# A change to a kernel

A Trainium2 kernel in Tile. Each change is traced through the code before it is run; then its result is given, and at the end why.

## The inputs

From the reference program:

~~~python
kernel_name = 'mk_adj_preln_d2_adj_256_2c36fb'
~~~

The reference program's inputs, by name, type and shape:

~~~text
x: float32 [16, 1024, 256]
adj: int32 [16, 1024, 1024]
L0_gnn_gamma1: float32 [256]
L0_gnn_beta1: float32 [256]
L0_gnn_gamma2: float32 [256]
L0_gnn_beta2: float32 [256]
L0_gnn_W1: float32 [256, 1024]
L0_gnn_b1: float32 [1024]
L0_gnn_W2: float32 [1024, 256]
L0_gnn_b2: float32 [256]
L1_gnn_W: float32 [256, 256]
L1_gnn_a_1: float32 [256, 1]
L1_gnn_a_2: float32 [256, 1]
L1_gnn_a_12: float32 [256, 256]
L1_gnn_W_1: float32 [256, 256]
L1_gnn_W_2: float32 [256, 256]
~~~

## The kernel

This version passes the check below. Parts that the changes do not touch are left out, as marked.

~~~python
import math
from contextlib import ExitStack
import concourse.bass as bass
import concourse.tile as tile
from concourse import mybir
from concourse.masks import make_identity
from concourse._compat import with_exitstack
F32 = mybir.dt.float32
BF16 = mybir.dt.bfloat16
FP8 = mybir.dt.float8e5
I32 = mybir.dt.int32
AF = mybir.ActivationFunctionType
ALU = mybir.AluOpType
P = 128
EPS = 1e-5
NEG = -(2.0**53)
NEG8 = -57344.0
SHIFT = 32.0
DEN_MIN = 1.0e-24
DEN_MAX = 1.0e36
ALPHA = 0.2
@with_exitstack
# ... lines 23 to 42 left out
):
    nc = tc.nc
    B, N, D = x.shape
    DFF = W1.shape[1]
    H, HD = 8, D // 8
    SLOT = 64
    NT = N // P
    NPAIR = H // 2
    DC = D // P
    FC = DFF // P
    QW = 512
    NQH = N // QW
    TPH = QW // P
    SCALE = 1.0 / math.sqrt(HD)
    const = ctx.enter_context(tc.tile_pool(name="const", bufs=1))
    xp = ctx.enter_context(tc.tile_pool(name="xp", bufs=2))
    adjp = ctx.enter_context(tc.tile_pool(name="adjp", bufs=2))
    mqp = ctx.enter_context(tc.tile_pool(name="mqp", bufs=NT + 2))
    mkp = ctx.enter_context(tc.tile_pool(name="mkp", bufs=NT))
    bigp = ctx.enter_context(tc.tile_pool(name="bigp", bufs=3))
    midp = ctx.enter_context(tc.tile_pool(name="midp", bufs=5))
    rowp = ctx.enter_context(tc.tile_pool(name="rowp", bufs=5))
    tmpp = ctx.enter_context(tc.tile_pool(name="tmpp", bufs=2))
    smallp = ctx.enter_context(tc.tile_pool(name="smallp", bufs=3))
    psc = ctx.enter_context(tc.tile_pool(name="psc", bufs=3, space=bass.MemoryType.PSUM))
    psm = ctx.enter_context(tc.tile_pool(name="psm", bufs=2, space=bass.MemoryType.PSUM))
    def sc_tile(name):
        return psc.tile([P, 2, QW], F32, tag="sc", name=name)
    def ps_tile(shape, name, dtype=F32):
        return psm.tile(shape, dtype, tag="ps", name=name)
    def load_x():
        xt = xp.tile([P, NT, D], F32, tag="x", name=f"x_{b}")
        nc.sync.dma_start(xt, x[bass.ds(bi, 1)].rearrange("o (t p) d -> p (o t) d", p=P))
        return xt
    def load_mask(t):
        a = adjp.tile([P, N], I32, tag="adj", name=f"adj_{b}_{t}")
        nc.sync.dma_start(a, adj[bass.ds(bi, 1), t * P : (t + 1) * P, :].rearrange("o p k -> p (o k)"))
        m = mqp.tile([P, N], BF16, tag="mq", name=f"mq_{b}_{t}")
        nc.vector.tensor_scalar(m, a, 0.0, NEG, op0=ALU.is_le, op1=ALU.mult)
        return m
    ident = const.tile([P, P], F32, name="ident")
    make_identity(nc, ident)
    identb = const.tile([P, P], BF16, name="identb")
    nc.vector.tensor_copy(identb, ident)
    mhalf = const.tile([P, NT], F32, name="mhalf")
    nc.gpsimd.memset(mhalf, -0.5)
    def broadcast_row(src, name):
        t = const.tile([P, D], F32, name=name)
        nc.scalar.dma_start(t, bass.AP(tensor=src.tensor, offset=src.offset, ap=[[0, P], [1, D]]))
        return t
    def columns(src, n, name):
        t = const.tile([P, n], F32, name=name)
        nc.scalar.dma_start(t, bass.AP(tensor=src.tensor, offset=src.offset, ap=[[1, P], [P, n]]))
        return t
    def weight(src, name):
        k, n = src.shape
        t = const.tile([P, k // P, n], F32, name=name)
        nc.scalar.dma_start(t, src.rearrange("(c p) n -> p c n", p=P))
        return t
    g1 = broadcast_row(gamma1, "g1")
    be1 = broadcast_row(beta1, "be1")
# ... lines 104 to 115 left out
    def norm_stats(src, nt, name):
        st = smallp.tile([P, nt, nc.vector.BN_STATS_DIM], F32, tag="st", name=f"st_{name}")
        mv = smallp.tile([P, nt, nc.vector.BN_AGGR_DIM], F32, tag="mv", name=f"mv_{name}")
        for t in range(nt):
            nc.vector.bn_stats(st[:, t, :], src[:, t, :])
            nc.vector.bn_aggr(mv[:, t, :], st[:, t, :])
        ve = smallp.tile([P, nt], F32, tag="ve", name=f"ve_{name}")
        nc.vector.tensor_scalar_add(ve, mv[:, :, 1], EPS)
        rs = smallp.tile([P, nt], F32, tag="rs", name=f"rs_{name}")
        nc.gpsimd.tensor_tensor(rs, ve, mhalf[:, :nt], op=ALU.pow)
        return mv, rs
    def normalize(dst, src, mv, rs, t):
        nc.vector.tensor_scalar(
            dst, src, mv[:, t, 0:1], rs[:, t : t + 1], op0=ALU.subtract, op1=ALU.mult
        )
    b = 0
    with tc.For_i(0, B, 1) as bi:
# ... lines 133 to 135 left out
        h = midp.tile([P, NT, D], F32, tag="mid", name=f"h_{b}")
# ... lines 137 to 139 left out
        va = bigp.tile([P, NT, H, SLOT], F32, tag="big", name=f"va_{b}")
# ... lines 141 to 143 left out
        kT = bigp.tile([P, NPAIR, N], F32, tag="big", name=f"kT_{b}")
        for t in range(NT):
            nrm = tmpp.tile([P, D], F32, tag="w1", bufs=4, name=f"nrm_{b}_{t}")
# ... lines 147 to 159 left out
        qT = bigp.tile([P, NPAIR, N], F32, tag="big", name=f"qT_{b}")
        for t in range(NT):
            mx = smallp.tile([P, H], F32, tag="mx", name=f"mx_{b}_{t}")
            for pr in range(NPAIR):
                sc = [sc_tile(f"s1_{b}_{t}_{pr}_{j}") for j in range(2)]
                for c in range(NQH):
                    for j in range(2):
                        r = j * SLOT
                        nc.tensor.matmul(
                            sc[j][:, c, :],
                            kT[r : r + HD, pr, t * P : (t + 1) * P],
                            kT[r : r + HD, pr, c * QW : (c + 1) * QW],
                            start=True,
                            stop=True,
                        )
                for j in range(2):
                    s = sc[j].rearrange("p c k -> p (c k)")
                    nc.vector.tensor_tensor_reduce(
# ... lines 178 to 182 left out
                        op0=ALU.add,
                        op1=ALU.max,
                        accum_out=mx[:, 2 * pr + j : 2 * pr + j + 1],
                    )
            bad = smallp.tile([P, H], F32, tag="bad", name=f"bad_{b}_{t}")
            nc.vector.tensor_scalar(bad, mx, 1.0e23, 0.0, op0=ALU.mult, op1=ALU.mult)
            qa = tmpp.tile([P, H, SLOT], F32, tag="w2", name=f"qa_{b}_{t}")
# ... lines 190 to 198 left out
        for kt in range(NT):
# ... lines 200 to 202 left out
            m = mkp.tile([P, N], BF16, tag="mk", name=f"mk_{b}_{kt}")
            nc.scalar.copy(m, pt.rearrange("p t q -> p (t q)"))
            mk.append(m)
        def scores(pr, qh, kt):
            sc = sc_tile(f"s2_{b}_{pr}_{qh}_{kt}")
            qs = slice(qh * QW, (qh + 1) * QW)
            for j in range(2):
                nc.tensor.matmul(sc[:, j, :], identb, mk[kt][:, qs], start=True, stop=False)
            for j in range(2):
                r = j * SLOT
                nc.tensor.matmul(
                    sc[:, j, :],
                    kT[r : r + HD + 1, pr, kt * P : (kt + 1) * P],
                    qT[r : r + HD + 1, pr, qs],
                    start=False,
                    stop=True,
                )
            e = rowp.tile([P, 2, QW], F32, tag="row", name=f"e_{b}_{pr}_{qh}_{kt}")
            nc.scalar.activation(e, sc, AF.Exp, scale=SCALE)
            return e
        o_ps = {}
        def weigh(pr, qh, kt, e):
            if kt == 0:
                o_ps[pr, qh] = ps_tile([P, QW], f"o_{b}_{pr}_{qh}")
            o = o_ps[pr, qh]
            for j in range(2):
                nc.tensor.matmul(
                    o[j * SLOT : (j + 1) * SLOT, :],
                    va[:, kt, 2 * pr + j, :],
                    e[:, j, :],
                    start=(kt == 0),
                    stop=(kt == NT - 1),
                )
            if kt < NT - 1:
                return
            os = tmpp.tile([P, QW], F32, tag="w2", name=f"os_{b}_{pr}_{qh}")
            nc.vector.tensor_copy(os, o)
            pt = ps_tile([P, TPH, 2, SLOT], f"pto_{b}_{pr}_{qh}")
            for t in range(TPH):
                nc.tensor.transpose(
                    pt[:, t].rearrange("p j s -> p (j s)"), os[:, t * P : (t + 1) * P], ident
                )
            rl = smallp.tile([P, TPH, 2], F32, tag="rl", name=f"rl_{b}_{pr}_{qh}")
            nc.vector.reciprocal(rl, pt[:, :, :, HD])
            ot = tmpp.tile([P, TPH, 2, HD], F32, tag="w1", bufs=4, name=f"ot_{b}_{pr}_{qh}")
            nc.vector.tensor_mul(
                ot, pt[:, :, :, :HD], rl.unsqueeze(3).to_broadcast([P, TPH, 2, HD])
            )
            hs = h[:, qh * TPH : (qh + 1) * TPH, pr * 2 * HD : (pr + 1) * 2 * HD]
            nc.gpsimd.tensor_add(hs, hs, ot.rearrange("p t j d -> p t (j d)"))
        units = [(pr, qh, kt) for pr in range(NPAIR) for qh in range(NQH) for kt in range(NT)]
        before = None
        for u in units:
            e = scores(*u)
            if before is not None:
                weigh(*before)
            before = (*u, e)
        weigh(*before)
        mv, rs = norm_stats(h, NT, f"c{b}")
        for qh in range(NQH):
            y = rowp.tile([P, TPH, D], F32, tag="row", name=f"y_{b}_{qh}")
            yT = midp.tile([P, DC, QW], F32, tag="mid", name=f"yT_{b}_{qh}")
# ... lines 265 to 281 left out
            hid = bigp.tile([P, FC, QW], F32, tag="big", name=f"hid_{b}_{qh}")
# ... lines 283 to 309 left out
        fT = midp.tile([P, DC, N], F32, tag="mid", name=f"fT_{b}")
        for qh in range(NQH):
            ft = rowp.tile([P, TPH, D], F32, tag="row", name=f"ft_{b}_{qh}")
# ... lines 313 to 321 left out
        hT = midp.tile([P, DC, N], F32, tag="mid", name=f"hT_{b}")
        tT = midp.tile([P, DC, N], F32, tag="mid", name=f"tT_{b}")
        def project(dst, wt, src, name, bias=None):
            for oc in range(DC):
                pp = sc_tile(f"{name}_{b}_{oc}")
# ... lines 327 to 335 left out
                pf = pp.rearrange("p c q -> p (c q)")
                if bias is None:
                    nc.scalar.copy(dst[:, oc, :], pf)
                else:
                    nc.vector.tensor_scalar_add(dst[:, oc, :], pf, bias[:, oc : oc + 1])
        project(hT, wl, fT, "phT")
# ... lines 342 to 352 left out
        ay = smallp.tile([P, NT], F32, tag="ay", name=f"ay_{b}")
        nc.vector.tensor_copy(ay, pay)
        gw = midp.tile([P, NT, D], F32, tag="mid", name=f"gw_{b}")
# ... lines 356 to 367 left out
        def logits(t):
# ... lines 369 to 378 left out
            e = rowp.tile([P, N], F32, tag="row", name=f"e1_{b}_{t}")
# ... lines 380 to 382 left out
            m1 = smallp.tile([P, 3], F32, tag="m1", name=f"m1_{b}_{t}")
            nc.vector.tensor_tensor_reduce(
                e, e, mq[t], 1.0, -3.0e38, op0=ALU.add, op1=ALU.max, accum_out=m1[:, 0:1]
            )
            nc.vector.scalar_tensor_tensor(e, e, ALPHA, e, op0=ALU.mult, op1=ALU.max)
            nc.vector.scalar_tensor_tensor(
                m1[:, 1:2], m1[:, 0:1], ALPHA, m1[:, 0:1], op0=ALU.mult, op1=ALU.max
            )
            nc.vector.tensor_scalar_mul(m1[:, 2:3], m1[:, 1:2], -1.0)
            l1 = smallp.tile([P, 2], F32, tag="l1", name=f"l1_{b}_{t}")
            nc.scalar.activation(e, e, AF.Exp, bias=m1[:, 2:3], accum_out=l1[:, 0:1])
            nc.vector.reciprocal(l1[:, 1:2], l1[:, 0:1])
            return e, l1
        def attend(t, e, l1):
            pt = sc_tile(f"ptp_{b}_{t}").rearrange("p c (k q) -> p (c k) q", q=P)
            for kt in range(NT):
                nc.tensor.transpose(pt[:, kt, :], e[:, kt * P : (kt + 1) * P], ident)
            pT = rowp.tile([P, NT, P], F32, tag="row", name=f"pT_{b}_{t}")
            nc.scalar.copy(pT[:, : NT // 2], pt[:, : NT // 2])
            nc.vector.tensor_copy(pT[:, NT // 2 :], pt[:, NT // 2 :])
            pf = ps_tile([P, D], f"pf_{b}_{t}")
            for dc in range(DC):
                nc.tensor.matmul(
                    pf,
                    fT[:, dc, t * P : (t + 1) * P],
                    wo1[:, dc, :],
                    start=(dc == 0),
                    stop=(dc == DC - 1),
                )
            z = tmpp.tile([P, D], F32, tag="w1", bufs=4, name=f"z_{b}_{t}")
            nc.scalar.copy(z, pf)
            pa = ps_tile([P, D], f"pa_{b}_{t}")
            for kt in range(NT):
                nc.tensor.matmul(
                    pa, pT[:, kt, :], gw[:, kt, :], start=(kt == 0), stop=(kt == NT - 1)
                )
            nc.vector.scalar_tensor_tensor(z, pa, l1[:, 1:2], z, op0=ALU.mult, op1=ALU.add)
            en = tmpp.tile([P, D], F32, tag="w1", bufs=4, name=f"en_{b}_{t}")
            nc.vector.tensor_scalar_min(en, z, 0.0)
            nc.scalar.activation(en, en, AF.Exp)
            nc.vector.tensor_scalar_add(en, en, -1.0)
            nc.vector.scalar_tensor_tensor(z, z, 0.0, en, op0=ALU.max, op1=ALU.add)
            nc.gpsimd.tensor_add(z, z, xt[:, t, :])
            nc.sync.dma_start(out[bass.ds(bi, 1), t * P : (t + 1) * P, :].rearrange("o p d -> p (o d)"), z)
        before = None
        for t in range(NT):
            e, l1 = logits(t)
            if before is not None:
                attend(*before)
            before = (t, e, l1)
        attend(*before)
@with_exitstack
def fast_path(
# ... lines 436 to 455 left out
):
    nc = tc.nc
    B, N, D = x.shape
    DFF = W1.shape[1]
    H, HD = 8, D // 8
    GH = 4
    NG = H // GH
    NT = N // P
    DC = D // P
    FC = DFF // P
    QW = 512
    NQH = N // QW
    TPH = QW // P
    CW = 256
    NCH = N // CW
    TPC = CW // P
    SCALE = 1.0 / math.sqrt(HD)
    pool = lambda name, bufs, **kw: ctx.enter_context(tc.tile_pool(name=name, bufs=bufs, **kw))
# ... lines 474 to 489 left out
    def ps_tile(shape, name, dtype=F32):
        return psm.tile(shape, dtype, tag="ps", name=name)
    quarters = [True]
    def matmul(out, lhsT, rhs, start=True, stop=True):
        if not quarters[0]:
            nc.tensor.matmul(out, lhsT, rhs, start=start, stop=stop)
            return
        for c in range(0, P, HD):
            nc.tensor.matmul(out[c : c + HD], lhsT[:, c : c + HD], rhs, start=start, stop=stop)
    def rows(src, b, t, cols=slice(None)):
        pair = src[b, t // 2 * 2 * P : (t // 2 + 1) * 2 * P, cols]
        return pair.rearrange("(p r) d -> p r d", r=2)[:, t % 2, :]
    def fetch_mask(b, t):
        halves = []
        for c in range(0, N, QW):
            a = adjp.tile([P, QW], I32, tag="adj", name=f"adj_{b}_{t}_{c}")
            nc.sync.dma_start(a, rows(adj, b, t, slice(c, c + QW)))
            halves.append(a)
        return b, t, halves
    def convert_mask(b, t, halves):
        m = mqp.tile([P, N], FP8, tag="mq", name=f"mq_{b}_{t}")
        for i, a in enumerate(halves):
            nc.vector.tensor_scalar(
                m[:, i * QW : (i + 1) * QW], a, 0.0, NEG8, op0=ALU.is_le, op1=ALU.mult, saturate=False
            )
        return m
    ident = const.tile([P, P], F32, name="ident")
    make_identity(nc, ident)
    ident8 = const.tile([P, P], FP8, name="ident8")
    nc.vector.tensor_copy(ident8, ident, saturate=False)
    ones = const.tile([P, HD], F32, name="ones")
    nc.gpsimd.memset(ones, 1.0)
    minus1 = const.tile([P, 1], F32, name="minus1")
    nc.gpsimd.memset(minus1, -1.0)
    mhalf = const.tile([P, NT], F32, name="mhalf")
    nc.gpsimd.memset(mhalf, -0.5)
    def broadcast_row(src, name):
        t = const.tile([P, D], F32, name=name)
        nc.scalar.dma_start(t, bass.AP(tensor=src.tensor, offset=src.offset, ap=[[0, P], [1, D]]))
        return t
    def columns(src, n, name):
        t = const.tile([P, n], F32, name=name)
        nc.scalar.dma_start(t, bass.AP(tensor=src.tensor, offset=src.offset, ap=[[1, P], [P, n]]))
        return t
    weights_to_load = []
    def weight(src, name, pad=0):
        k, n = src.shape
        t = const.tile([P, k // P, n + pad], F32, name=name)
        weights_to_load.append((t[:, :, :n], src))
        return t
    g1 = broadcast_row(gamma1, "g1")
    be1 = broadcast_row(beta1, "be1")
# ... lines 542 to 551 left out
    wm = const.tile([P, DC, D], F32, name="wm")
    w_a2 = const.tile([P, DC], F32, name="w_a2")
    shift = const.tile([P, 1], F32, name="shift")
    nc.gpsimd.memset(shift, -SHIFT)
    gw = const.tile([P, NT, D + 2], F32, name="gw")
    nc.gpsimd.memset(gw[:, :, D + 1 : D + 2], 1.0)
    dens = const.tile([P, B * NT], F32, name="dens")
    def setup():
        stage = midp.tile([P, 4, DC, D], F32, tag="mid", name="stage")
        wl, wa, wT, wb = (stage[:, i] for i in range(4))
        weights_to_load.extend([(wl, W), (wa, a_12)])
        for t, src in weights_to_load:
            nc.scalar.dma_start(t, src.rearrange("(c p) n -> p c n", p=P))
        yield
        for oc in range(DC):
            pt = ps_tile([P, DC, P], f"p_wT_{oc}")
            for ic in range(DC):
                nc.tensor.transpose(pt[:, ic, :], wl[:, ic, oc * P : (oc + 1) * P], ident)
            nc.scalar.copy(wT[:, oc, :], pt.rearrange("p c q -> p (c q)"))
        clock[0] += 0.5
        yield
        def product(dst, lhs, rhs, n, name):
            for oc in range(DC):
                pp = ps_tile([P, n], f"p_{name}_{oc}")
                for kc in range(DC):
                    matmul(
                        pp,
                        lhs[:, kc, oc * P : (oc + 1) * P],
                        rhs[:, kc, :n],
                        start=(kc == 0),
                        stop=(kc == DC - 1),
                    )
                nc.scalar.copy(dst[:, oc, :], pp)
        product(wb, wa, wT, D, "wb")
        clock[0] += 1.7
        yield
        product(wm, wT, wb, D, "wm")
        product(w_a2.unsqueeze(2), wT, a2c.unsqueeze(2), 1, "w_a2")
        product(wo2[:, :, D : D + 1], wT, a1c.unsqueeze(2), 1, "w_a1")
        nc.gpsimd.memset(wo2[:, :, D + 1 : D + 2], 0.0)
        clock[0] += 2.0
        yield
    def norm_stats(srcs, name):
        nt = len(srcs)
        st = smallp.tile([P, nt, nc.vector.BN_STATS_DIM], F32, tag="st", name=f"st_{name}")
        mv = smallp.tile([P, nt, nc.vector.BN_AGGR_DIM], F32, tag="mv", name=f"mv_{name}")
        for t in range(nt):
            nc.vector.bn_stats(st[:, t, :], srcs[t])
            nc.vector.bn_aggr(mv[:, t, :], st[:, t, :])
        ve = smallp.tile([P, nt], F32, tag="ve", name=f"ve_{name}")
        nc.vector.tensor_scalar_add(ve, mv[:, :, 1], EPS)
        rs = smallp.tile([P, nt], F32, tag="rs", name=f"rs_{name}")
        nc.gpsimd.tensor_tensor(rs, ve, mhalf[:, :nt], op=ALU.pow)
        return mv, rs
    def normalize(dst, src, mv, rs, t):
        nc.vector.tensor_scalar(
            dst, src, mv[:, t, 0:1], rs[:, t : t + 1], op0=ALU.subtract, op1=ALU.mult
        )
    clock = [0.0]
    deferred = []
    def defer(us, f):
        deferred.append((clock[0] + us, len(deferred), f))
        return clock[0] + us
    def run_deferred(until=0.0):
        while True:
            due = [d for d in deferred if d[0] <= max(until, clock[0])]
            if not due:
                return
            d = min(due, key=lambda d: d[:2])
            deferred.remove(d)
            d[2]()
    hs = {}
    def prologue(b, st):
        h = hs[b] = hp.tile([P, NT, D], F32, tag="h", name=f"h_{b}")
        va = st["va"] = vp.tile([P, NT, D], F32, tag="va", name=f"va_{b}")
        kT = st["kT"] = vp.tile([P, NG, N], F32, tag="kT", name=f"kT_{b}")
        stats = {}
        def load(i):
            ts = slice(i * TPC, (i + 1) * TPC)
            nc.sync.dma_start(
                h[:, ts, :], x[b, i * CW : (i + 1) * CW, :].rearrange("(p r) d -> p r d", r=TPC)
            )
        def measure(i, which):
            stats[which, i] = norm_stats(
                [h[:, i * TPC + j, :] for j in range(TPC)], f"{which}{b}_{i}"
            )
        def rectify(i):
            mv, rs = stats["a", i]
            nm = smallp.tile([P, TPC], F32, tag="nm", name=f"nm_{b}_{i}")
            nc.vector.scalar_tensor_tensor(
                nm, mv[:, :, 0], -1.0, rs, op0=ALU.mult, op1=ALU.mult
            )
            for j in range(TPC):
                t = i * TPC + j
                nc.scalar.activation(
                    h[:, t, :], h[:, t, :], AF.Relu, bias=nm[:, j : j + 1], scale=rs[:, j : j + 1]
                )
        def value(i):
            mv, rs = stats["b", i]
            for j in range(TPC):
                t = i * TPC + j
                nrm = tmpp.tile([P, D], F32, tag="w1", bufs=5, name=f"nrm_{b}_{t}")
                normalize(nrm, h[:, t, :], mv, rs, j)
                nc.gpsimd.tensor_mul(nrm, nrm, g1)
                nc.gpsimd.tensor_add(va[:, t, :], nrm, be1)
        def turn(i):
            clock[0] += 0.5
            pt = ps_tile([P, NG, CW], f"ptk_{b}_{i}")
            for g in range(NG):
                for j in range(TPC):
                    nc.tensor.transpose(
                        pt[:, g, j * P : (j + 1) * P], va[:, i * TPC + j, g * P : (g + 1) * P], ident
                    )
            nc.scalar.copy(kT[:, :, i * CW : (i + 1) * CW], pt)
        steps = [
            load,
            lambda i: measure(i, "a"),
            rectify,
            lambda i: measure(i, "b"),
            value,
            lambda i: turns.append((1, lambda: turn(i))),
        ]
        for k in range(NCH + len(steps) - 1):
            for n in reversed(range(len(steps))):
                if 0 <= k - n < NCH:
                    steps[n](k - n)
            yield
    def turn_masks(b, qh, st):
        ts = list(range(qh * TPH, (qh + 1) * TPH))
        raw = fetch_mask(b, ts[0])
        yield
        m = mkp.tile([P, NT // 2, QW, 2], FP8, tag="mk", name=f"mk_{b}_{qh}")
        st[qh] = m
        pairs = m.rearrange("p m q r -> p m (q r)").bitcast(BF16)
        mq = convert_mask(*raw)
        raw = fetch_mask(b, ts[1])
        for i in range(TPH):
            yield
            nc.sync.dma_start_transpose(pairs[:, :, i * P : (i + 1) * P], mq.bitcast(BF16))
            if i + 1 < TPH:
                mq = convert_mask(*raw)
            if i + 2 < TPH:
                raw = fetch_mask(b, ts[i + 2])
    turns = []
    open_sums = [0]
    def make_turns():
        room = 3 - open_sums[0] - bool(summed) if open_sums[0] else 100
        while turns and turns[0][0] <= room:
            n, f = turns.pop(0)
            room -= n
            f()
    scored, weighed, summed, totalled = [], [], [], []
    def total(b, qh, g, os, acc):
        den = ps_tile([P, QW], f"den_{b}_{g}_{qh}")
        for j in range(GH):
            nc.tensor.matmul(
                den[j * HD : (j + 1) * HD, :], ones, acc[j // 2][:, j % 2, :], start=True, stop=True
            )
        ds = tmpp.tile([P, QW], F32, tag="w2", bufs=3, name=f"ds_{b}_{g}_{qh}")
        nc.scalar.copy(ds, den)
        totalled.append((b, qh, g, ds, os))
    finished = {}
    def finish(b, qh, g, ds, os):
# ... lines 715 to 718 left out
        for n, c in (("ds", ds), ("os", os)):
            pt = ps_tile([P, TPH, P], f"pt{n}_{b}_{g}_{qh}")
            for t in range(TPH):
                nc.tensor.transpose(pt[:, t, :], c[:, t * P : (t + 1) * P], ident)
            pts.append(pt.rearrange("p t (j d) -> p t j d", d=HD))
        rl = smallp.tile([P, TPH, GH], F32, tag="rl", name=f"rl_{b}_{g}_{qh}")
        nc.vector.reciprocal(rl, pts[0][:, :, :, 0])
        ot = tmpp.tile([P, TPH, GH, HD], F32, tag="w2", bufs=3, name=f"ot_{b}_{g}_{qh}")
# ... lines 727 to 729 left out
    def attention(b, st):
        va, kT = st["va"], st["kT"]
        def scores(qh, g, kt):
            qs = slice(qh * QW, (qh + 1) * QW)
            sc = [
                psc.tile([P, 2, QW], F32, tag=f"sc{i}", name=f"s_{b}_{g}_{qh}_{kt}_{i}") for i in range(2)
            ]
            by_pe = b == 0
            if by_pe:
                for j in range(GH):
                    nc.tensor.matmul(
                        sc[j // 2][:, j % 2, :], ident8, st[qh][:, kt // 2, :, kt % 2], start=True, stop=False
                    )
                clock[0] += 0.9
            for j in range(GH):
                r = slice(j * HD, (j + 1) * HD)
                nc.tensor.matmul(
                    sc[j // 2][:, j % 2, :],
                    kT[r, g, kt * P : (kt + 1) * P],
                    kT[r, g, qs],
                    start=not by_pe,
                    stop=True,
                )
            mb = st[qh][:, kt // 2, :, kt % 2].unsqueeze(1).to_broadcast([P, 2, QW])
            es = []
            for i in range(2):
                if kt == 0:
                    e = accp.tile([P, 2, QW], F32, tag=f"acc{i}", name=f"acc_{b}_{g}_{qh}_{i}")
                else:
                    e = ep.tile([P, 2, QW], F32, tag="e", name=f"e_{b}_{g}_{qh}_{kt}_{i}")
                masked = sc[i]
                if not by_pe:
                    nc.vector.tensor_tensor(e, masked, mb, op=ALU.add)
                    masked = e
                nc.scalar.activation(e, masked, AF.Exp, scale=SCALE)
                es.append(e)
            return es
        acc = {}
        def weigh(qh, g, kt, es):
            if kt == 0:
                acc[g, qh] = pso.tile([P, QW], F32, tag="o", name=f"o_{b}_{g}_{qh}")
            o = acc[g, qh]
            for j in range(GH):
                nc.tensor.matmul(
                    o[j * HD : (j + 1) * HD, :],
                    va[:, kt, (g * GH + j) * HD : (g * GH + j + 1) * HD],
                    es[j // 2][:, j % 2, :],
                    start=(kt == 0),
                    stop=(kt == NT - 1),
                )
            if kt == NT - 1:
                c = tmpp.tile([P, QW], F32, tag="w2", bufs=3, name=f"os_{b}_{g}_{qh}")
                nc.vector.tensor_copy(c, o)
                weighed.append((b, qh, g, c, sums[g, qh]))
        sums = {}
        def add_up(qh, g, kt, es):
            if b == 0:
                for e, a, engine in zip(es, sums[g, qh], (nc.vector, nc.gpsimd)):
                    engine.tensor_add(a, a, e)
                return
            for e, a in zip(es, sums[g, qh]):
                nc.gpsimd.dma_start(a, e, accum_op=ALU.add)
        units = [(qh, g, kt) for qh in range(NQH) for g in range(NG) for kt in range(NT)]
        for u in units:
            make_turns()
            es = scores(*u)
            go_on()
            qh, g, kt = u
            if kt == 0:
                sums[g, qh] = es
            else:
                defer(1.5, lambda u=u, es=es: add_up(*u, es))
            scored.append((weigh, (*u, es)))
            yield
    def go_on():
        was_weighed, was_summed, was_totalled = weighed[:], summed[:], totalled[:]
        for l in (weighed, summed, totalled):
            l.clear()
        if scored:
            f, args = scored.pop()
            f(*args)
        summed.extend(was_weighed)
        for args in was_summed:
            total(*args)
        for args in was_totalled:
            turns.append((2, lambda args=args: finish(*args)))
        clock[0] += 2.0
    def close_attention():
        for _ in range(4):
            make_turns()
            go_on()
            yield
        make_turns()
        quarters[0] = False
    def prepare(b, st, c):
        h = hs[b]
        assert finished[b, c // 2] == NG
        ts = range(c * TPC, (c + 1) * TPC)
        mv, rs = norm_stats([h[:, t, :] for t in ts], f"c{b}_{c}")
        def apply():
            y = tmpp.tile([P, TPC, D], F32, tag="y", name=f"y_{b}_{c}")
            for i, t in enumerate(ts):
                normalize(y[:, i, :], h[:, t, :], mv, rs, i)
            st["y", c] = y, None
        st["y", c] = None, defer(5.0, apply)
    def rest(b, st, tail):
        h = hs[b]
        xt = []
        def load(c):
            for t in range(c * TPC, (c + 1) * TPC):
                xt.append(xbp.tile([P, D], F32, tag="xb", name=f"xb_{b}_{t}"))
                nc.sync.dma_start(xt[t], rows(x, b, t))
        def add_residuals(t):
            nc.gpsimd.tensor_add(h[:, t, :], h[:, t, :], b2r)
            nc.gpsimd.tensor_add(xt[t], xt[t], h[:, t, :])
        yT, turned = {}, set()
        def ask(turn, c):
            def f():
                clock[0] += 0.5
                turn(c)
                turned.add((turn, c))
            turns.append((1, f))
        def wait_for(turn, c):
            while (turn, c) not in turned:
                yield 0.0, None
        def turn(c):
            if st["y", c][1] is not None:
                run_deferred(st["y", c][1])
            y = st["y", c][0]
            for i in range(TPC):
                defer(4.0 * i + 2.0, lambda t=c * TPC + i: add_residuals(t))
            yT[c] = tmpp.tile([P, DC, CW], F32, tag="yT", name=f"yT_{b}_{c}")
            pt = ps_tile([P, DC, CW], f"pty_{b}_{c}")
            for dc in range(DC):
                for i in range(TPC):
                    nc.tensor.transpose(
                        pt[:, dc, i * P : (i + 1) * P], y[:, i, dc * P : (dc + 1) * P], ident
                    )
            for dc in range(DC):
                nc.vector.tensor_scalar(
                    yT[c][:, dc, :],
                    pt[:, dc, :],
                    g2[:, dc : dc + 1],
                    be2[:, dc : dc + 1],
                    op0=ALU.mult,
                    op1=ALU.add,
                )
        def expand(c):
            yield from wait_for(turn, c)
            hid = midp.tile([P, FC, CW], F32, tag="mid", name=f"hid_{b}_{c}")
            for f0 in range(0, FC, 2):
                ph = ps_tile([P, 2, CW], f"ph_{b}_{c}_{f0}")
                for i in range(2):
                    for dc in range(DC):
                        matmul(
                            ph[:, i, :],
                            w1[:, dc, (f0 + i) * P : (f0 + i + 1) * P],
                            yT[c][:, dc, :],
                            start=(dc == 0),
                            stop=(dc == DC - 1),
                        )
                nc.vector.tensor_tensor(
                    hid[:, f0 : f0 + 2, :],
                    ph,
                    b1c[:, f0 : f0 + 2].unsqueeze(2).to_broadcast([P, 2, CW]),
                    op=ALU.add,
                )
                yield 1.75, True
            return hid, defer(1.0, lambda: nc.scalar.activation(hid, hid, AF.Gelu))
        def contract(c, hid):
            hid, ready = hid
            run_deferred(ready)
            for i in range(TPC):
                t = c * TPC + i
                po = ps_tile([P, D], f"po_{b}_{t}")
                for f in range(FC):
# ... lines 906 to 912 left out
                    if f == FC // 2 - 1:
                        open_sums[0] = 1
                        yield 1.75, True
                        open_sums[0] = 0
                nc.vector.tensor_add(xt[t], po, xt[t])
                yield 1.75, True
        ft, ready1 = {}, {}
        def prepare1(c):
            mv, rs = norm_stats(xt[c * TPC : (c + 1) * TPC], f"d{b}_{c}")
            def apply():
                ft[c] = tmpp.tile([P, TPC, D], F32, tag="y", name=f"ft_{b}_{c}")
                for i in range(TPC):
                    normalize(ft[c][:, i, :], xt[c * TPC + i], mv, rs, i)
            ready1[c] = defer(5.0, apply)
        def turn1(c):
            run_deferred(ready1[c])
            fT = st["fT"]
            pt = ps_tile([P, DC, CW], f"ptf_{b}_{c}")
            for i in range(TPC):
                for dc in range(DC):
                    nc.tensor.transpose(
                        pt[:, dc, i * P : (i + 1) * P], ft[c][:, i, dc * P : (dc + 1) * P], ident
                    )
            nc.scalar.activation(fT[:, :, c * CW : (c + 1) * CW], pt, AF.Relu)
# ... lines 937 to 949 left out
        def values(t, fT):
            pg = ps_tile([P, D + 2], f"pg_{b}_{t}")
            for dc in range(DC):
                matmul(
                    pg,
                    fT[:, dc, t * P : (t + 1) * P],
                    wo2[:, dc, :],
                    start=(dc == 0),
                    stop=(dc == DC - 1),
                )
            (nc.vector.tensor_copy if t % 2 else nc.scalar.copy)(gw[:, t, : D + 1], pg[:, : D + 1])
        def weights(c, i):
            lg = ps_tile([P, 2, CW], f"lg_{b}_{c}_{i}")
            for j in range(2):
                for dc in range(DC):
                    matmul(
                        lg[:, j, :],
                        uT[:, dc, (2 * i + j) * P : (2 * i + j + 1) * P],
                        fT[:, dc, c * CW : (c + 1) * CW],
                        start=(dc == 0),
                        stop=(dc == DC - 1),
                    )
            e = lp1.tile([P, 2, CW], F32, tag="e1", name=f"e1_{b}_{c}_{i}")
            qs = slice(c % 2 * CW, (c % 2 + 1) * CW)
            for j in range(2):
                kt = 2 * i + j
                nc.vector.scalar_tensor_tensor(
                    e[:, j, :], lg[:, j, :], gw[:, kt, D : D + 1], st[c // 2][:, kt // 2, qs, kt % 2],
                    op0=ALU.add, op1=ALU.add,
                )
            nc.vector.scalar_tensor_tensor(e, e, ALPHA, e, op0=ALU.mult, op1=ALU.max)
            ready = defer(2.5, lambda: nc.scalar.activation(e, e, AF.Exp, bias=shift))
            return e, ready
        def own(t):
            z = tmpp.tile([P, D], F32, tag="w1", bufs=5, name=f"z_{b}_{t}")
            pf = ps_tile([P, D], f"pf_{b}_{t}")
            for dc in range(DC):
                matmul(
                    pf,
                    fT[:, dc, t * P : (t + 1) * P],
                    wo1[:, dc, :],
                    start=(dc == 0),
                    stop=(dc == DC - 1),
                )
            nc.scalar.activation(z, pf, AF.Identity, bias=minus1)
            return z
        def attend(t, es):
            run_deferred(max(ready for _, ready in es))
            z = own(t)
            yield 0.9, True
            pa = ps_tile([P, D + 2], f"pa_{b}_{t}")
            for kt in range(NT):
                matmul(
                    pa,
                    es[kt // 2][0][:, kt % 2, t % TPC * P : (t % TPC + 1) * P],
                    gw[:, kt, :],
                    start=(kt == 0),
                    stop=(kt == NT - 1),
                )
                if kt == NT // 2 - 1:
                    open_sums[0] = 1
                    yield 1.75, True
                    open_sums[0] = 0
            n = b * NT + t
            rl = smallp.tile([P, 1], F32, tag="l1", name=f"l1_{b}_{t}")
            nc.vector.tensor_copy(dens[:, n : n + 1], pa[:, D + 1 : D + 2])
            nc.vector.reciprocal(rl, dens[:, n : n + 1])
            nc.vector.scalar_tensor_tensor(z, pa[:, :D], rl, z, op0=ALU.mult, op1=ALU.add)
            en = tmpp.tile([P, D], F32, tag="w1", bufs=5, name=f"en_{b}_{t}")
            def store():
                nc.vector.scalar_tensor_tensor(en, en, 1.0, xt[t], op0=ALU.min, op1=ALU.add)
                nc.vector.scalar_tensor_tensor(z, z, -1.0, en, op0=ALU.max, op1=ALU.add)
                nc.sync.dma_start(rows(out, b, t), z)
            defer(1.0, lambda: nc.scalar.activation(en, z, AF.Exp, bias=ones[:, 0:1]))
            defer(6.0, store)
            yield 1.75, True
        load(0)
        ask(turn, 0)
        load(1)
        hid = {0: (yield from expand(0))}
        ask(turn, 1)
        yield from tail()
        while finished.get((b, 1), 0) < NG:
            yield 0.0, None
        prepare(b, st, 2)
        load(2)
        hid[1] = yield from expand(1)
        ask(turn, 2)
        prepare(b, st, 3)
        yield from contract(0, hid[0])
        load(3)
        hid[2] = yield from expand(2)
        ask(turn, 3)
        prepare1(0)
        yield from contract(1, hid[1])
        hid[3] = yield from expand(3)
        prepare1(1)
        fT = st["fT"] = midp.tile([P, DC, N], F32, tag="mid", name=f"fT_{b}")
        ask(turn1, 0)
        yield from contract(2, hid[2])
        prepare1(2)
        ask(turn1, 1)
        yield from contract(3, hid[3])
        uT = midp.tile([P, DC, N], F32, tag="mid", name=f"uT_{b}")
        prepare1(3)
        ask(turn1, 2)
        t = 0
        for qh in range(NQH):
            for oc in range(DC):
                for c in range(2 * qh, 2 * qh + 2):
                    yield from wait_for(turn1, c)
                project(qh, oc, fT, uT)
                yield 1.75, True
                for _ in range(2):
                    values(t, fT)
                    t += 1
                    yield 0.9, t % 2 == 0
                if qh == 0 and oc == 0:
                    ask(turn1, 3)
        before = None
        for c in range(NCH):
            es = []
            for i in range(NT // 2):
                es.append(weights(c, i))
                yield 1.75, True
                if before is not None and i == 1:
                    for t in range(TPC):
                        yield from attend((c - 1) * TPC + t, before)
            before = es
        def tail():
            for i in range(TPC):
                yield from attend((NCH - 1) * TPC + i, before)
        return tail
    B_US = 138.0
    def spread(pieces, n, start, end):
        yield start
        for i, _ in enumerate(pieces):
            yield start + (end - start) * (i + 1) / n
    states = [{} for _ in range(B + 1)]
    def stream_a():
        for b in range(B):
            yield from spread(attention(b, states[b]), 32, b, b + 1)
        yield from spread(close_attention(), 4, B, B + 0.05)
    def stream_b():
        tail = lambda: iter([(8.6, True)])
        for b in range(B):
            done = 0.0
            place = b + 0.98
            yield place
            pieces = rest(b, states[b], tail)
            while True:
                try:
                    us, others = next(pieces)
                except StopIteration as end:
                    tail = end.value
                    print("DONE",b,done,place,places[1])
                    break
                clock[0] += us
                done += us
                if others is None:
                    if places[1] is None:
                        make_turns()
                    else:
                        place = max(place, places[1] + 1e-6)
                elif others:
                    place = max(place, b + 1 + done / B_US)
                yield place
        for us, _ in tail():
            clock[0] += us
            yield B + 1
    def stream_p():
        for b in range(B):
            for c in range(2):
                yield b + 0.85 + 0.05 * c
                prepare(b, states[b], c)
    def stream_c():
        for b in range(B):
            yield from spread(prologue(b, states[b]), 9, b - 0.6, b - 0.05 + (0.15 if b == 0 else 0.0))
    def stream_m():
        for b in range(B):
            for qh in range(NQH):
                yield from spread(turn_masks(b, qh, states[b]), 5, b + 0.5 * qh - 0.23, b + 0.5 * qh - 0.03)
    def stream_s():
        yield -0.3
        for i, _ in enumerate(setup()):
            yield 0.25 + 0.05 * i
    streams = [stream_s(), stream_a(), stream_b(), stream_p(), stream_c(), stream_m()]
    places = [next(s, None) for s in streams]
    while any(p is not None for p in places):
        i = min((p, i) for i, p in enumerate(places) if p is not None)[1]
        places[i] = next(streams[i], None)
        run_deferred()
    clock[0] += 100.0
    run_deferred()
    good = ep.tile([P, B * NT], F32, tag="e", name="good")
    nc.vector.tensor_scalar(good, dens, DEN_MIN, None, op0=ALU.is_ge)
    nc.vector.scalar_tensor_tensor(good, dens, DEN_MAX, good, op0=ALU.is_le, op1=ALU.mult)
    seen = smallp.tile([P, 2], F32, tag="seen", name="seen")
    nc.vector.tensor_reduce(seen[:, 0:1], good, axis=mybir.AxisListType.X, op=ALU.add)
    sq = ep.tile([P, DC * D + 2 * DC], F32, tag="e", name="sq")
    for src, o, n in ((wm, 0, DC * D), (w_a2, DC * D, DC), (wo2[:, :, D], DC * D + DC, DC)):
        src = src.rearrange("p c n -> p (c n)") if len(src.shape) == 3 else src
        nc.vector.tensor_tensor(sq[:, o : o + n], src, src, op=ALU.mult)
    nc.vector.tensor_reduce(seen[:, 1:2], sq, axis=mybir.AxisListType.X, op=ALU.add)
    pn = ps_tile([1, 2], "pn")
    nc.tensor.matmul(pn, ones[:, 0:1], seen, start=True, stop=True)
    fit = smallp.tile([1, 2], F32, tag="fit", name="fit")
    nc.vector.tensor_scalar(fit[:, 0:1], pn[:, 0:1], float(P * B * NT), None, op0=ALU.is_ge)
    nc.vector.tensor_scalar(fit[:, 1:2], pn[:, 1:2], 1.0e4, None, op0=ALU.is_le)
    nc.vector.tensor_mul(fit[:, 0:1], fit[:, 0:1], fit[:, 1:2])
    nc.vector.tensor_scalar(redo, fit[:, 0:1], -1.0, 1.0, op0=ALU.mult, op1=ALU.add)
    last = {}
    for i in nc.cur_bb.bb.instructions:
        if i.engine in last:
            tc.add_manual_dep(
# ... lines 1165 to 1170 left out
BOUND = 72.0
def kernel_body(tc, x, adj, gamma1, beta1, *rest):
    nc = tc.nc
    D = x.shape[2]
    with tc.tile_pool(name="flags", bufs=1) as flags:
        flag = flags.tile([1, 1], I32, name="bounded")
        redo = flags.tile([1, 1], I32, name="redo")
        with tc.tile_pool(name="bound", bufs=1) as pool:
            r = pool.tile([1, 2, D], F32, name="bound_rows")
# ... lines 1180 to 1183 left out
            m = pool.tile([1, 2], F32, name="bound_max")
            nc.vector.tensor_reduce(
                m, r, axis=mybir.AxisListType.X, op=ALU.max, apply_absolute_value=True
            )
            s = pool.tile([1, 1], F32, name="bound_sum")
            nc.vector.tensor_scalar_mul(s, m[:, 1:2], math.sqrt(32.0))
            nc.vector.scalar_tensor_tensor(s, m[:, 0:1], 16.0, s, op0=ALU.mult, op1=ALU.add)
            nc.vector.tensor_scalar(
                flag, s, math.sqrt(BOUND * math.sqrt(32.0)), None, op0=ALU.is_le
            )
        nc.vector.tensor_scalar(redo, flag, -1.0, 1.0, op0=ALU.mult, op1=ALU.add)
        bounded = nc.values_load(flag[0:1, 0:1], min_val=0, max_val=1)
        with tc.If(bounded > 0):
            fast_path(tc, x, adj, gamma1, beta1, *rest, redo)
        again = nc.values_load(redo[0:1, 0:1], min_val=0, max_val=1)
        with tc.If(again > 0):
            general_path(tc, x, adj, gamma1, beta1, *rest)
_INS = [
    "x", "adj", "L0_gnn_gamma1", "L0_gnn_beta1", "L0_gnn_gamma2", "L0_gnn_beta2",
# ... lines 1203 to 1205 left out
def kernel(**inputs):
    import numpy as _np
    import concourse.bacc as _bacc
    import concourse.tile as _tile
    from concourse import mybir as _mybir
    from concourse.bass_utils import run_bass_kernel_spmd as _run
    nc = _bacc.Bacc("TRN2", target_bir_lowering=False, num_devices=1)
    arrays, args = {}, []
    for name in _INS:
        a = _np.ascontiguousarray(inputs[name])
        arrays[f"in_{name}_dram"] = a
        args.append(nc.dram_tensor(f"in_{name}_dram", a.shape, _mybir.dt.from_np(a.dtype), kind="ExternalInput").ap())
    shape = inputs["x"].shape
    args.append(nc.dram_tensor("out_0_dram", shape, _mybir.dt.float32, kind="ExternalOutput").ap())
    with _tile.TileContext(nc) as tc:
        kernel_body(tc, *args)
    r = _run(nc, [arrays], core_ids=[0])
    return r.results[0]["out_0_dram"]
~~~

## The check

Each version is built for the chip and then run in the instruction-level simulator with its race detector on. The run must end, and the outputs must be finite and agree with the reference within bounds. A version can fail by a data race, a semaphore race, a deadlock, NaN or inf, wrong values, a read of memory that it has not written, or a refusal by the build. The simulator fills memory that was never written with NaN and refuses most reads of bytes that still belong to an earlier tile. Tile gives a tile its slot at its first write; tiles of one tag take their slots in the order in which the code first writes them, while other ready work may be reordered; a deadlock over slots is found when the kernel is built.

## Change 1, to the kernel above

~~~diff
--- before.py
+++ after.py
@@ -669,7 +669,7 @@
             rectify,
             lambda i: measure(i, "b"),
             value,
-            lambda i: turns.append((1, lambda: turn(i))),
+            lambda i: later.append((1, lambda: turn(i))),
         ]
         for k in range(NCH + len(steps) - 1):
             for n in reversed(range(len(steps))):
@@ -692,7 +692,7 @@
                 mq = convert_mask(*raw)
             if i + 2 < TPH:
                 raw = fetch_mask(b, ts[i + 2])
-    turns = []
+    turns, later = [], []
     open_sums = [0]
     def make_turns():
         room = 3 - open_sums[0] - bool(summed) if open_sums[0] else 100
@@ -700,6 +700,9 @@
             n, f = turns.pop(0)
             room -= n
             f()
+            if not turns and room > 0:
+                turns.extend(later[: min(room, 1)])
+                del later[: min(room, 1)]
     scored, weighed, summed, totalled = [], [], [], []
     def total(b, qh, g, os, acc):
         den = ps_tile([P, QW], f"den_{b}_{g}_{qh}")
@@ -761,9 +764,11 @@
                 if not by_pe:
                     nc.vector.tensor_tensor(e, masked, mb, op=ALU.add)
                     masked = e
-                nc.scalar.activation(e, masked, AF.Exp, scale=SCALE)
                 es.append(e)
-            return es
+                weights = lambda e=e, masked=masked: nc.scalar.activation(e, masked, AF.Exp, scale=SCALE)
+                if i == 0:
+                    weights()
+            return es, weights
         acc = {}
         def weigh(qh, g, kt, es):
             if kt == 0:
@@ -791,9 +796,13 @@
                 nc.gpsimd.dma_start(a, e, accum_op=ALU.add)
         units = [(qh, g, kt) for qh in range(NQH) for g in range(NG) for kt in range(NT)]
         for u in units:
+            if u == units[0]:
+                turns.extend(later)
+                later.clear()
             make_turns()
-            es = scores(*u)
+            es, rest_of_weights = scores(*u)
             go_on()
+            rest_of_weights()
             qh, g, kt = u
             if kt == 0:
                 sums[g, qh] = es
@@ -832,7 +841,7 @@
                 normalize(y[:, i, :], h[:, t, :], mv, rs, i)
             st["y", c] = y, None
         st["y", c] = None, defer(5.0, apply)
-    def rest(b, st, tail):
+    def rest(b, st, tails):
         h = hs[b]
         xt = []
         def load(c):
@@ -1025,10 +1034,11 @@
             yield 1.75, True
         load(0)
         ask(turn, 0)
+        yield
         load(1)
         hid = {0: (yield from expand(0))}
         ask(turn, 1)
-        yield from tail()
+        yield from tails[b]()
         while finished.get((b, 1), 0) < NG:
             yield 0.0, None
         prepare(b, st, 2)
@@ -1079,31 +1089,24 @@
         def tail():
             for i in range(TPC):
                 yield from attend((NCH - 1) * TPC + i, before)
-        return tail
+        tails[b + 1] = tail
     B_US = 138.0
     def spread(pieces, n, start, end):
         yield start
         for i, _ in enumerate(pieces):
             yield start + (end - start) * (i + 1) / n
     states = [{} for _ in range(B + 1)]
+    tails = {0: lambda: iter([(8.6, True)])}
     def stream_a():
         for b in range(B):
             yield from spread(attention(b, states[b]), 32, b, b + 1)
         yield from spread(close_attention(), 4, B, B + 0.05)
     def stream_b():
-        tail = lambda: iter([(8.6, True)])
         for b in range(B):
             done = 0.0
             place = b + 0.98
             yield place
-            pieces = rest(b, states[b], tail)
-            while True:
-                try:
-                    us, others = next(pieces)
-                except StopIteration as end:
-                    tail = end.value
-                    print("DONE",b,done,place,places[1])
-                    break
+            for us, others in states[b]["rest"]:
                 clock[0] += us
                 done += us
                 if others is None:
@@ -1114,7 +1117,8 @@
                 elif others:
                     place = max(place, b + 1 + done / B_US)
                 yield place
-        for us, _ in tail():
+            print("DONE",b,done,place,places[1])
+        for us, _ in tails[B]():
             clock[0] += us
             yield B + 1
     def stream_p():
@@ -1122,6 +1126,9 @@
             for c in range(2):
                 yield b + 0.85 + 0.05 * c
                 prepare(b, states[b], c)
+            yield b + 0.94
+            pieces = states[b]["rest"] = rest(b, states[b], tails)
+            next(pieces)
     def stream_c():
         for b in range(B):
             yield from spread(prologue(b, states[b]), 9, b - 0.6, b - 0.05 + (0.15 if b == 0 else 0.0))
~~~

### Trace

1. Hunks in order.
 (a) The prologue's last step appends `turn(i)` to `later` instead of `turns`. It touches the writes of `kT` and the PSUM tag "ps".
 (b) `later` is created beside `turns`.
 (c) `make_turns` may move one entry of `later` into `turns`, inside its loop after a turn has run.
 (d) `scores` returns the second Exp (i = 1) as a lambda. Tags "e", "acc1", "sc1".
 (e) Unit `units[0]` moves all of `later` into `turns`; the second Exp runs after `go_on()`.
 (f) `rest` takes a dict `tails`, gains a bare `yield` after its first load and `ask`, and stores its tail under `b + 1`.
 (g) `stream_b` iterates `states[b]["rest"]`.
 (h) `stream_p` creates that generator at b + 0.94 and primes it.

2. Constants. `spread(attention(...), 32, ...)` matches units = NQH·NG·NT = 2·2·8 with N = 1024 and D = 256. So NT = 8, NCH = 4 and CW = 256. The prologue has NCH + 6 − 1 = 9 pieces, which agrees with the 9 passed to `spread`.

3. (d) The deferred Exp. Does anything read `es[1]` before its Exp is traced? In unit u the order is `scores(u)`, `go_on()`, `rest_of_weights()`, then `scored.append((weigh, (*u, es)))`. `go_on` pops the entry of unit u−1, whose second Exp was traced at the end of u−1's own body. `add_up` for u is deferred after `rest_of_weights()`. For kt = 0, `sums[g, qh] = es` is set afterwards too. The lambda binds `e=e, masked=masked`, and the returned `weights` is the i = 1 one. Closed by the order of the statements.

4. (d) Slots. For b = 0 the first write of the i = 1 tile is now its Exp, after the writes made in `go_on`. The tag "e" still sees i = 0 of u, then i = 1 of u, then u+1. "sc1" is read by the second Exp before u+1's matmuls claim a later tile in code order. What `go_on` adds in between are matmuls on the previous `es`, a copy to `c`, and `total`'s denominator matmuls and copy; none needs unit u's second `e`. No cycle appears in the printed lines.

5. (f)–(h) Generator handling. `next(pieces)` at b + 0.94 runs `load(0)` and `ask(turn, 0)` and stops at the bare `yield`. `stream_b` first iterates at b + 0.98, so the key "rest" exists. The `None` value is consumed by `next`, so the unpacking `us, others` never meets it. `prepare(b, ..., 0)` and `(…, 1)` are issued at 0.85 and 0.90, before the ask. `tails[0]` yields (8.6, True), and `tails[b + 1]` is set at the end of `rest`, before iteration b + 1 or `tails[B]()` uses it. Sound.

6. (a), (c), (e) Who writes `kT`, and when? The writer is `nc.scalar.copy(kT[:, :, i * CW : (i + 1) * CW], pt)` inside `turn(i)`, and no other printed line writes it. For b = 0 `stream_c` spreads from −0.6 to −0.05 + 0.15 = 0.1. Piece k runs at place −0.6 + 0.7·k/9. The turn step is number 5, so `turn(i)` is appended at piece k = 5 + i:
 - i = 0: −0.211
 - i = 1: −0.133
 - i = 2: −0.056
 - i = 3: +0.022
 `stream_a` starts at place 0, and unit 1 runs at 1/32 = 0.031. So unit 0 runs with three entries in `later`, and the fourth arrives between units 0 and 1.

7. Unit 0. `turns.extend(later)` moves turns 0, 1 and 2; `open_sums[0]` is 0, so room = 100 and all three run. `kT` columns 0..767 are written. Its scores read `kT[r, 0, 0:128]` and `kT[r, 0, 0:512]`, which are covered.

8. Unit 1. `turn(3)` is now in `later`. The condition `u == units[0]` is false. `make_turns` tests `while turns and ...`; `turns` is empty, so the body never runs, and the refill `turns.extend(later[: min(room, 1)])` stands inside that body. `turn(3)` therefore stays. Formerly the entry went straight into `turns` and ran here.

9. Does something else put an entry in `turns` before kt = 6? The printed producers are `go_on` (finish, after an attention sum) and `ask` in `rest` (first at 0.94). For group g = 0 the last unit is 7. Its weigh runs in unit 8's `go_on` and fills `weighed`; unit 9 moves it to `summed`; unit 10 runs `total`; unit 11 appends `finish` to `turns`. Unit 12's `make_turns` pops it, and only then is `turn(3)` moved and run. `setup` and the mask stream never touch `turns`. No producer exists for units 1..11.

10. Units 2..5 (kt = 2..5) read stationary columns 256..767, which are written. Unit 6 (qh = 0, g = 0, kt = 6) issues `kT[r, g, kt * P : (kt + 1) * P]` = columns 768..895, and unit 7 reads 896..1023. Those columns of `kT_0` get their first write in unit 12. Could Tile reorder the late copy ahead? Dependencies follow the traced order, so the later copy is a write after these reads and waits for them. `kT_0` is the first tile of its tag, so no older `kT` data stands in its place. The read meets bytes nobody has written under that tile.

11. Does it propagate? Unit 6's matmul takes those columns as stationary operand, so by the product `lhsT.T @ rhs` stated in the Trainium skill's TensorE page, every score row of that key tile is derived from unwritten bytes. The Exp and both sums take them in. NaN would follow, but the read comes first.

12. Later batches. For b ≥ 1 the prologue ends at b − 0.05, so all four turns exist before unit 0 of that batch, which flushes what remains. Only b = 0, with its shift of 0.15, falls through. Parts left out (`finish`, `contract`) do not bear on units 1..7 of b = 0.

13. Weighing. The Exp shift and generator rework look sound. The fault is certain on every schedule: `turn(3)` of the first batch is stranded in `later` until unit 12, while units 6 and 7 read `kT` columns 768..1023. The expected first failure is a read of never-written memory; the fallback appearance is NaN from the same bytes.

Verdict before the run: it reads memory that it has not written, or goes out of bounds (chance of passing: 4 in 100).

### Result

The version read memory that it had not written, or went out of bounds.

~~~text
RuntimeError: Attempt to read data for sbuf tensor kT_0_179 (id: 35) accessed memory that's uninitialized
~~~

## Trying a fix

Steps 8 to 10 already found this fault. The message names `kT_0_179`, batch 0's `kT`; 179 is a name suffix and 35 the tensor's id. It gives no column range, so units 6 and 7, with columns 768 to 1023, come from those steps. `turn(3)` needs a way out of `later` before unit 6.

~~~diff
--- before.py
+++ after.py
@@ -797,5 +797,5 @@
         units = [(qh, g, kt) for qh in range(NQH) for g in range(NG) for kt in range(NT)]
         for u in units:
-            if u == units[0]:
+            if u[:2] == units[0][:2]:
                 turns.extend(later)
                 later.clear()
~~~

The flush now acts in all eight units of the first group. `turn(3)` of batch 0, appended at 0.022, reaches `turns` at unit 1, place 0.031; `open_sums[0]` is 0, so it runs before units 6 and 7. In later batches `later` is empty after unit 0, so pacing there stays. What remains is a hidden fault: a small room at some later unit 0, or slots of the earlier `load(0)`, whose pool is left out. Chance of passing: 85 in 100.

The patched version passed the check.

The pass confirms that the read is gone and that the earlier `load(0)` brings no failure here; it was not run on a chip. The patch cures the fault: the flush at unit 1 gives `turn(3)` its old place. The trickle for later batches stays. A refill ahead of the `while` in `make_turns` would also serve, but would release later batches' turns sooner. The forecast's worry over left-out slots was a guess.

## Why change 1 failed

The deciding rule comes from the code and the message: a tile's bytes need a write traced before a plain matmul reads them. Before the change these columns were protected by the direct `turns.append((1, lambda: turn(i)))`, which let unit 1's `make_turns` run the turn.

A chip would be harmed: the order lies in the program, so the scores come from whatever bytes were there. `redo` tests only the bounds on `dens` and the squared weights, so plausible garbage goes through.

The trace in hindsight. The forecast was right, and by the true cause. Step 8 decided it, with the places of step 6 and the columns of step 10; recounted, −0.211, −0.133, −0.056 and 0.022 hold, as does unit 12.

One phrase in step 9 is loose, though true of what the `make_turns` of those units can find: "No producer exists for units 1..11". Unit 11's `go_on` appends `finish`, as the same step says, so units 1..10 add nothing and it is unit 12 that first finds an entry.

The failing run settled that the unwritten read is met before any NaN. Its message comes from the simulator, so the build had found no deadlock over slots (step 4), and the generators of step 5 had been traced to their end without a missing key. It stopped at the read, so the values that the delayed Exp of step 3 gives, and step 12's claim about later batches, were left open. The patched version keeps both the delayed Exp and the flush at unit 0 of each batch, and its pass bears them out for the inputs of the check. No deciding step rested on left-out lines.

To carry over. When a change moves queued work into a second list, compute when the last entry arrives and check that a refill can still run while the first list is empty, before the first reader of what that entry writes.
